# A change to a kernel

A Trainium2 kernel in Tile for eight cores. Each change is traced through the code before it is run; then its result is given, and at the end why.

## The inputs

From the reference program:

~~~python
kernel_name = 'mk_xattn_ffn_d1_seqx_r2_5c1a54'
~~~

The reference program's inputs, by name, type and shape, before any split over the cores:

~~~text
x: bfloat16 [2, 1024, 2048]
ctx_4096: bfloat16 [2, 2048, 2048]
L0_xattn_x1_scale: bfloat16 [1]
L0_xattn_x1_zp: bfloat16 [1]
L0_xattn_x2_scale: bfloat16 [1]
L0_xattn_x2_zp: bfloat16 [1]
L0_ffn_w_gate: bfloat16 [1024, 2048]
L0_ffn_s_wgate: bfloat16 [1024]
L0_ffn_w_up: bfloat16 [1024, 2048]
L0_ffn_s_wup: bfloat16 [1024]
L0_ffn_w_down: bfloat16 [2048, 1024]
L0_ffn_s_wdown: bfloat16 [2048]
L0_ffn_inv_gate: bfloat16 [2048]
L0_ffn_inv_up: bfloat16 [2048]
L0_ffn_inv_inter: bfloat16 [1024]
~~~

## The kernel

This version passes the check below.

~~~python
import concourse.bass as bass
import concourse.tile as tile
from concourse import mybir
from concourse.libnrt import (
    PhysicalAddress,
    get_dma_mask_from_physical,
    logical_to_physical_core_id,
)
from concourse.masks import make_identity
F32 = mybir.dt.float32
F16 = mybir.dt.float16
BF16 = mybir.dt.bfloat16
I16 = mybir.dt.int16
ALU = mybir.AluOpType
ACTF = mybir.ActivationFunctionType
GROUPS = [list(range(8))]
EPS = 1e-5
BIG = 1536.0
NT = 10
def input_shard_spec():
    eight = ("core_a", "core_b", "hbm")
    return {
        "x": ("core_a", ("core_b", "hbm"), None),
        "ctx_4096": ("core_a", None, None),
        "L0_ffn_w_gate": (eight, None),
        "L0_ffn_w_up": (eight, None),
        "L0_ffn_w_down": (eight, None),
    }
def kernel(tc, ins, outs):
    nc = tc.nc
    V, A, T, G = nc.vector, nc.scalar, nc.tensor, nc.gpsimd
    out = outs[0]
    x_d = ins["x"].rearrange("b s d -> (b s) d")
    ctx_d = ins["ctx_4096"].rearrange("b s d -> (b s) d")
    wg_d, wu_d, wd_d = ins["L0_ffn_w_gate"], ins["L0_ffn_w_up"], ins["L0_ffn_w_down"]
    out_v = out.rearrange("b s d -> (b s) d").rearrange("(r t p) c -> t p r c", r=8, t=2)
    P = tc.sbuf_pool(name="persist", bufs=1)
    TP = tc.psum_pool(name="tp", bufs=2)
    ACC = tc.psum_pool(name="acc", bufs=6)
    S4 = tc.sbuf_pool(name="s4", bufs=6)
    SM = tc.sbuf_pool(name="small", bufs=4)
    QT = tc.sbuf_pool(name="qt", bufs=4)
    WGU = tc.sbuf_pool(name="wgu", bufs=1)
    with tc.manual_schedule(), P as P, TP as TP, ACC as ACC, S4 as S4, SM as SM, QT as QT, WGU as WGU:
        bc = {}
        def row(t, n):
            w = t.shape[-1]
            G.memset(t[:, :].bitcast(F32), 0.0)
            nc.sync.dma_start(out=t[0:128:32, :], in_=ins["L0_ffn_" + n][:].unsqueeze(0).to_broadcast([4, w]))
        def spread(t):
            v = t[:, :].bitcast(F32)
            V.stream_shuffle(v, v, [0] * 32)
        x2 = [P.tile([128, 2048], F32, name=f"x2_{t}") for t in range(2)]
        x_t = [x2[t][:, 1024:2048].bitcast(BF16) for t in range(2)]
        for h in range(2):
            nc.sync.dma_start(out=x_t[0][:, h * 1024:(h + 1) * 1024], in_=x_d[0:128, h * 1024:(h + 1) * 1024])
        raw = P.tile([128, 4], BF16, name="rawsc")
        for i, n in enumerate(("x1_scale", "x2_scale", "x1_zp", "x2_zp")):
            nc.sync.dma_start(out=raw[:, i:i + 1], in_=ins["L0_xattn_" + n][:].unsqueeze(0).to_broadcast([128, 1]))
        nc.sync.dma_start(out=x_t[1], in_=x_d[128:256, :])
        rx0 = P.tile([128, 8192], BF16, name="rx0")
        rx1 = P.tile([128, 8192], BF16, name="rx1")
        ab = {}
        for i, n in enumerate(("inv_gate", "inv_up")):
            bc[n] = rx1[:, i * 2048:(i + 1) * 2048]
            ab[n] = rx1[:, (2 + i) * 2048:(3 + i) * 2048]
        id16 = P.tile([128, 128], F16, name="id16")
        idb = P.tile([128, 128], BF16, name="idb")
        make_identity(nc, idb[:])
        make_identity(nc, id16[:])
        half = P.tile([128, 1], F32, name="half")
        G.memset(half[:], -0.5)
        big = P.tile([128, 2], F32, name="big")
        G.memset(big[:, 0:1], BIG)
        G.memset(big[:, 1:2], -BIG)
        ones = P.tile([128, 1], F16, name="ones")
        G.memset(ones[:], 1.0)
        sc4 = P.tile([128, 4], F32, name="sc4")
        rs = P.tile([128, 2], F32, name="rs")
        nz1 = P.tile([128, 1], F32, name="nz1")
        s12 = P.tile([128, 1], F32, name="s12")
        nsz = P.tile([128, 1], F32, name="nsz")
        rs1, rs2 = rs[:, 0:1], rs[:, 1:2]
        z1, z2 = sc4[:, 2:3], sc4[:, 3:4]
        wps = TP.tile([128, 4, 128], F32, name="wps", tag="tps")
        for i in range(66):
            T.matmul(wps[:, 0, :], id16[:], id16[:], start=True, stop=True)
        rx0v = [rx0[:, i * 1024:(i + 1) * 1024] for i in range(8)]
        sh_g = [v.rearrange("p (k i) -> p k i", k=8) for v in rx0v[0:2]]
        sh_u = [v.rearrange("p (k i) -> p k i", k=8) for v in rx0v[2:4]]
        sh_d = [v.rearrange("p (a b c) -> p a b c", a=4, b=2) for v in rx0v[4:6]]
        rd = rx0v[6:8]
        def power(ve):
            r = SM.tile([128, 1], F32, name="rstd", tag="rstd")
            G.tensor_tensor(r[:], ve[:], half[:], ALU.pow)
            return r
        def stats_begin():
            return SM.tile([128, 4, 6], F32, name="st", tag="st")
        def stats_chunk(st, src, c):
            V.bn_stats(st[:, c, :], src[:, c * 512:(c + 1) * 512])
        def stats_end(st):
            mv = SM.tile([128, 2], F32, name="mv", tag="mv")
            V.bn_aggr(mv[:], st[:].rearrange("p a b -> p (a b)"))
            ve = SM.tile([128, 1], F32, name="ve", tag="ve")
            V.tensor_scalar(ve[:], mv[:, 1:2], EPS, None, ALU.add)
            return mv, power(ve)
        def transpose8(q, h, ident, dt):
            ps = TP.tile([128, 8, 128], dt, name="tps", tag="tps")
            for j in range(8):
                k = h * 8 + j
                T.transpose(ps[:, j, :], q[:, k * 128:(k + 1) * 128], ident[:])
            return ps
        x1T = [QT.tile([128, 16, 128], F16, name=f"x1T{t}", tag="qt") for t in range(2)]
        q1 = [S4.tile([128, 2048], F16, name=f"q1_{t}", tag="s4") for t in range(2)]
        def share(cc, sem, dst, src):
            return cc.remote_dma_broadcast_einops(dst, src, remote_sem=sem, repeat="R p c -> S p R c")
        def hs(h):
            return slice(h * 1024, (h + 1) * 1024)
        st = stats_begin()
        for c in range(4):
            stats_chunk(st, x_t[0], c)
        mv, rstd = stats_end(st)
        V.tensor_copy(sc4[:], raw[:])
        V.reciprocal(rs[:], sc4[:, 0:2])
        V.tensor_scalar(nz1[:], sc4[:, 2:3], -1.0, None, ALU.mult)
        V.tensor_tensor(s12[:], sc4[:, 0:1], sc4[:, 1:2], ALU.mult)
        V.scalar_tensor_tensor(nsz[:], s12[:], -1.0, sc4[:, 3:4], ALU.mult, ALU.mult)
        a0 = SM.tile([128, 1], F32, name="a", tag="a")
        b0 = SM.tile([128, 1], F32, name="b", tag="b")
        V.tensor_tensor(a0[:], rstd[:], rs1, ALU.mult)
        V.scalar_tensor_tensor(b0[:], mv[:, 0:1], a0[:, 0:1], z1, ALU.mult, ALU.subtract)
        def q1_p1(h, e=V):
            e.tensor_scalar(q1[0][:, hs(h)].bitcast(I16), x_t[0][:, hs(h)], a0[:, 0:1], b0[:, 0:1],
                            ALU.mult, ALU.subtract)
        def q1_p2(t, sl, e=V):
            e.tensor_scalar(q1[t][:, sl], q1[t][:, sl].bitcast(I16), 0.0, 255.0, ALU.max, ALU.min)
        sm1 = SM.tile([128, 2], F32, name="sm1", tag="sm1")
        nm1 = SM.tile([128, 1], F32, name="nm1", tag="nm1")
        ve1 = SM.tile([128, 1], F32, name="ve", tag="ve")
        A.activation(q1[1][:], x_t[1], ACTF.Identity, accum_out=sm1[:, 0:1])
        A.activation(nm1[:], sm1[:, 0:1], ACTF.Copy, scale=-1.0 / 2048)
        A.activation(q1[1][:], x_t[1], ACTF.Square, bias=nm1[:, 0:1], accum_out=sm1[:, 1:2])
        gW = [WGU.tile([128, 8, 8, 128], BF16, name=f"gw{p}") for p in range(2)]
        uW = [WGU.tile([128, 8, 8, 128], BF16, name=f"uw{p}") for p in range(2)]
        WS = (("g", "inv_gate"), ("u", "inv_up"))
        def ln2_head(t, st, meanwhile=None):
            mv, rstd = stats_end(st)
            if meanwhile:
                meanwhile()
            nb = SM.tile([128, 1], F32, name="nb", tag="b")
            V.scalar_tensor_tensor(nb[:], mv[:, 0:1], -1.0, rstd[:], ALU.mult, ALU.mult)
            xn = S4.tile([128, 2048], BF16, name="xn", tag="s4")
            an = S4.tile([128, 2048], BF16, name="an", tag="s4")
            A.activation(xn[:, hs(1)], x2[t][:, hs(1)], ACTF.Identity, scale=rstd[:, 0:1], bias=nb[:, 0:1])
            V.tensor_scalar(xn[:, hs(0)], x2[t][:, hs(0)], rstd[:, 0:1], nb[:, 0:1], ALU.mult, ALU.add)
            for h in range(2):
                V.tensor_scalar(an[:, hs(h)].bitcast(I16), xn[:, hs(h)].bitcast(I16), 0x7FFF, None, ALU.bitwise_and)
            return xn, an
        def ln2_scale(an, w, inv):
            q = S4.tile([128, 2048], F16, name="q2" + w, tag="s4")
            mx = SM.tile([128, 1], F32, name="mx", tag="mx")
            V.tensor_tensor_reduce(q[:].bitcast(BF16), an[:], ab[inv], 1.0, 0.0, ALU.mult, ALU.max, mx[:])
            sc = SM.tile([128, 1], F32, name="sc", tag="sc" + w)
            rq = SM.tile([128, 1], F32, name="rq", tag="rq")
            V.tensor_scalar(sc[:], mx[:], 1.0 / 127.0, 1e-8, ALU.mult, ALU.max)
            V.reciprocal(rq[:], sc[:])
            return q, sc, rq
        def ln2_q(xn, inv, q, rq, e1=G):
            for h in range(2):
                xs = S4.tile([128, 1024], F32, name="xs", tag="s4")
                (G, e1)[h].tensor_tensor(xs[:], xn[:, hs(h)], bc[inv][:, hs(h)], ALU.mult)
                A.activation(q[:, hs(h)].bitcast(I16), xs[:], ACTF.Copy, scale=rq[:, 0:1])
        def ln2_products(xn, inv, xs=None):
            xs = xs or [S4.tile([128, 1024], F32, name="xs", tag="s4")[:] for _ in range(2)]
            for h in range(2):
                G.tensor_tensor(xs[h], xn[:, hs(h)], bc[inv][:, hs(h)], ALU.mult)
            return xs
        def ln2_q_split(xs, q, rq):
            lo, hi = slice(0, 512), slice(512, 1024)
            A.activation(q[:, lo].bitcast(I16), xs[0][:, lo], ACTF.Copy, scale=rq[:, 0:1])
            V.tensor_scalar(q[:, hi].bitcast(I16), xs[0][:, hi], rq[:, 0:1], None, ALU.mult)
            A.activation(q[:, hs(1)].bitcast(I16), xs[1], ACTF.Copy, scale=rq[:, 0:1])
        def ln2_p2(q, hh=(0, 1)):
            for h in hh:
                V.tensor_copy(q[:, hs(h)], q[:, hs(h)].bitcast(I16))
        def ln2_t(q, qt, hh=(0, 1)):
            for h in hh:
                ps = transpose8(q, h, id16, F16)
                if h == 0:
                    V.tensor_copy(qt[:, 0:8, :], ps[:])
                else:
                    A.copy(qt[:, 8:16, :], ps[:])
        def new_qt(name):
            return QT.tile([128, 16, 128], F16, name=name, tag="qt")
        def mm_w(accs, qt, W, k, js):
            for j in js:
                T.matmul(accs[j][:], qt[:, k, :], W[k // 8][:, 4 * j:4 * j + 4, k % 8, :],
                         start=k == 0, stop=k == 15)
        def new_acc(n):
            return [ACC.tile([128, 512], F32, name="acc", tag="acc") for _ in range(n)]
        CP = tc.sbuf_pool(name="ctxp", bufs=1)
        with CP as CP:
            ctxA, ctxB = [None] * 16, [None] * 16
            def load(k, h):
                if h == 0 and k in (10, 12):
                    pair = S4.tile([128, 2048], F16, name="ctxP", tag="s4")
                    ctxA[k], ctxA[k + 1] = pair[:, 0:1024], pair[:, 1024:2048]
                if h == 0:
                    if not 10 <= k <= 13:
                        ctxA[k] = CP.tile([128, 1024], F16, name="ctxA", tag="ctxA", bufs=10)
                    ct = ctxA[k]
                else:
                    ct = CP.tile([128, 1024], F16, name=f"ctxB{k}")
                    ctxB[k] = ct
                nc.sync.dma_start(out=ct[:].bitcast(BF16), in_=ctx_d[k * 128:(k + 1) * 128, hs(h)])
            def p1(k, h, on_act):
                ct = (ctxA if h == 0 else ctxB)[k]
                r, i = ct[:].bitcast(BF16), ct[:].bitcast(I16)
                if on_act:
                    A.activation(i, r, ACTF.Identity, scale=rs2, bias=z2)
                else:
                    V.tensor_scalar(i, r, rs2, z2, ALU.mult, ALU.add)
            def p2(k, h):
                ct = (ctxA if h == 0 else ctxB)[k]
                V.tensor_scalar(ct[:], ct[:].bitcast(I16), 255.0, 0.0, ALU.min, ALU.max)
            def quant(k, h, on_act):
                p1(k, h, on_act)
                p2(k, h)
            acc0 = [ACC.tile([128, 512], F32, name="acc", tag="acc") for _ in range(4)]
            acc1 = [ACC.tile([128, 512], F32, name="acc", tag="acc") for _ in range(2)]
            def xmm(t, k, cs):
                acc = (acc0, acc1)[t]
                for c in cs:
                    src = ctxA[k] if c < 2 else ctxB[k]
                    T.matmul(acc[c][:], x1T[t][:, k, :], src[:, (c % 2) * 512:(c % 2 + 1) * 512],
                             start=k == 0, stop=k == (15 if t or c > 1 else 14))
            for k in range(2):
                load(k, 0)
                load(k, 1)
            q1_p1(0)
            q1_p1(1, G)
            q1_p2(0, hs(0))
            p1(0, 0, False)
            p2(0, 0)
            ps = transpose8(q1[0], 0, id16, F16)
            V.tensor_scalar(x1T[0][:, 0:8, :], ps[:], z1, None, ALU.subtract)
            p1(0, 1, False)
            p2(0, 1)
            def aabs(n):
                V.tensor_scalar(ab[n].bitcast(I16), bc[n].bitcast(I16), 0x7FFF, None, ALU.bitwise_and)
            on_act_b = (10, 12, 14, 15)
            def loads(k):
                if k < NT:
                    load(k, 0)
                    load(k, 1)
                elif k == NT:
                    for kk in range(NT, 16):
                        load(kk, 0)
            t1_next = 0
            def t1_mm(n):
                nonlocal t1_next
                for _ in range(n):
                    xmm(1, t1_next, range(2))
                    t1_next += 1
            def quant_slab(k, acts):
                for h in range(2):
                    p1(k, h, h in acts)
                for h in (1, 0):
                    p2(k, h)
            def keep_warm(n):
                for _ in range(n):
                    T.matmul(acc1[0][:, 0:128], id16[:], id16[:], start=True, stop=True)
            loads(2)
            loads(3)
            keep_warm(14)
            xmm(0, 0, range(4))
            keep_warm(14)
            p1(1, 0, False)
            V.tensor_scalar(ve1[:], sm1[:, 1:2], 1.0 / 2048, EPS, ALU.mult, ALU.add)
            r1 = power(ve1)
            q1_p2(0, hs(1), G)
            p1(1, 1, True)
            p2(1, 0)
            a1 = SM.tile([128, 1], F32, name="a", tag="a")
            b1 = SM.tile([128, 1], F32, name="b", tag="b")
            p2(1, 1)
            xmm(0, 1, range(4))
            loads(4)
            V.tensor_tensor(a1[:], r1[:], rs1, ALU.mult)
            V.scalar_tensor_tensor(b1[:], nm1[:], a1[:, 0:1], z1, ALU.mult, ALU.add)
            def q1_1(h):
                A.activation(q1[1][:, hs(h)].bitcast(I16), x_t[1][:, hs(h)], ACTF.Identity,
                             scale=a1[:, 0:1], bias=b1[:, 0:1])
            q1_1(0)
            p1(2, 0, False)
            p1(2, 1, False)
            p2(2, 0)
            p2(2, 1)
            xmm(0, 2, range(4))
            loads(5)
            p1(3, 0, True)
            q1_1(1)
            p1(3, 1, False)
            q1_p2(1, hs(0))
            tx = transpose8(q1[1], 0, id16, F16)
            p2(3, 1)
            p2(3, 0)
            V.tensor_scalar(x1T[1][:, 0:8, :], tx[:], z1, None, ALU.subtract)
            xmm(0, 3, range(4))
            t1_mm(3)
            loads(6)
            quant_slab(4, (0,))
            q1_p2(1, hs(1))
            xmm(0, 4, range(4))
            tx = transpose8(q1[1], 1, id16, F16)
            t1_mm(1)
            loads(7)
            quant_slab(5, (0,))
            xmm(0, 5, range(4))
            ps = transpose8(q1[0], 1, id16, F16)
            t1_mm(1)
            for k in range(6, NT):
                loads(k + 2)
                quant_slab(k, (0,))
                if k == 6:
                    A.activation(x1T[1][:, 8:16, :], tx[:], ACTF.Identity, bias=nz1[:, 0:1])
                if k == 7:
                    A.activation(x1T[0][:, 8:16, :], ps[:], ACTF.Identity, bias=nz1[:, 0:1])
                xmm(0, k, range(4))
                t1_mm(1)
            for k in range(NT, 16, 2):
                load(k, 1)
                load(k + 1, 1)
                p1(k, 0, True)
                p1(k + 1, 0, False)
                p2(k + 1, 0)
                p2(k, 0)
                xmm(0, k + 1, (0, 1))
                xmm(0, k, (0, 1))
                t1_mm(1)
            for src, at in ((wg_d, 0), (wu_d, 2048)):
                nc.sync.dma_start_transpose(out=rx0[:, at:at + 2048].rearrange("p (k i) -> p k i", k=16), in_=src[:, :])
            nc.sync.dma_start(out=bc["inv_gate"], in_=ins["L0_ffn_inv_gate"][:].unsqueeze(0).to_broadcast([128, 2048]))
            for i in range(2):
                nc.sync.dma_start(out=rd[i], in_=wd_d[i * 128:(i + 1) * 128, :])
            row(bc["inv_up"], "inv_up")
            def evac_x2(t, c, acc):
                sl = slice(c * 512, (c + 1) * 512)
                V.scalar_tensor_tensor(x2[t][:, sl], acc[:], s12[:, 0:1], x_t[t][:, sl], ALU.mult, ALU.add)
            st0 = stats_begin()
            for k in range(NT, 16):
                quant(k, 1, k in on_act_b)
                if k in (13, 14):
                    evac_x2(0, k - 13, acc0[k - 13])
                if k == 15:
                    stats_chunk(st0, x2[0], 0)
                    stats_chunk(st0, x2[0], 1)
                xmm(0, k, (2,))
                for kk in {13: (10, 11), 14: (12,), 15: (13, 14, 15)}.get(k, ()):
                    xmm(0, kk, (3,))
            COL = tc.collective(replica_groups=GROUPS, alternate_barrier_sems=True,
                                shared_outs=[w[:] for w in gW + uW], sems=8)
            cc = COL.__enter__()
            def share_w(i, w, sh):
                ks = slice(i % 2 * 4, i % 2 * 4 + 4)
                dst = w[:, :, ks, :]
                inc = share(cc, cc.sems[i], dst.rearrange("p r k i -> p r (k i)"),
                            sh[:, ks, :].rearrange("p k i -> p (k i)"))
                return i, inc, dst
            incs = [share_w(i, gW[i // 2], sh_g[i // 2]) for i in range(4)]
            def down_shard():
                for p in range(2):
                    ps = TP.tile([128, 4, 2, 128], BF16, name="tps", tag="tps")
                    for j in range(4):
                        for i in range(2):
                            T.transpose(ps[:, j, i, :], rd[i][:, (p * 4 + j) * 128:(p * 4 + j + 1) * 128], idb[:])
                    A.copy(sh_d[p], ps[:])
            beta = []
            def betas():
                for t in range(2):
                    pr = TP.tile([128, 1], F32, name="pr", tag="tps")
                    for k in range(16):
                        T.matmul(pr[:], x1T[t][:, k, :], ones[:], start=k == 0, stop=k == 15)
                    bt = P.tile([128, 1], F32, name=f"beta{t}")
                    A.activation(bt[:], pr[:], ACTF.Copy, scale=nsz[:, 0:1])
                    beta.append(bt)
            def evac_t1(*cs):
                for c in cs:
                    evac_x2(1, c, acc1[c])
                    stats_chunk(st1, x2[1], c)
            t1_mm(16 - t1_next)
            for c in (2, 3):
                evac_x2(0, c, acc0[c])
                stats_chunk(st0, x2[0], c)
                acc1.append(ACC.tile([128, 512], F32, name="acc", tag="acc"))
            xn0, an0 = ln2_head(0, st0, lambda: aabs("inv_gate"))
            for k in range(16):
                xmm(1, k, (2,))
            qg0, sg0, rqg0 = ln2_scale(an0, "g", "inv_gate")
            ln2_q_split(ln2_products(xn0, "inv_gate"), qg0, rqg0)
            ln2_p2(qg0, (0,))
            st1 = stats_begin()
            for k in range(12):
                xmm(1, k, (3,))
            evac_x2(1, 0, acc1[0])
            ln2_p2(qg0, (1,))
            tg0 = new_qt("tg0")
            ln2_t(qg0, tg0, (0,))
            for k in range(12, 16):
                xmm(1, k, (3,))
        DN = tc.sbuf_pool(name="dn", bufs=1)
        S2 = tc.sbuf_pool(name="s2p", bufs=4)
        with DN as DN, S2 as S2:
            dW = [DN.tile([128, 8, 1024], BF16, name=f"dn{p}") for p in range(2)]
            for n, w in (("s_wgate", 1024), ("s_wup", 1024), ("inv_inter", 1024), ("s_wdown", 2048)):
                bc[n] = DN.tile([128, w], BF16, name="bc_" + n)
            def bc_load(*names):
                for n in names:
                    w = bc[n].shape[-1]
                    nc.sync.dma_start(out=bc[n][:], in_=ins["L0_ffn_" + n][:].unsqueeze(0).to_broadcast([128, w]))
            def js_(j):
                return slice(j * 512, (j + 1) * 512)
            def inter_g(acc, sc):
                r = []
                for j in range(2):
                    g = S2.tile([128, 512], F32, name="g", tag="s2")
                    V.scalar_tensor_tensor(g[:], acc[j][:], sc[:, 0:1], bc["s_wgate"][:, js_(j)], ALU.mult, ALU.mult)
                    A.activation(g[:], g[:], ACTF.Silu)
                    r.append(g)
                return r
            def inter_pre(gs, sc):
                for j in range(2):
                    V.scalar_tensor_tensor(gs[j][:], gs[j][:], sc[:, 0:1], bc["s_wup"][:, js_(j)], ALU.mult, ALU.mult)
            def inter_begin():
                it = S4.tile([128, 1024], F32, name="it", tag="s4")
                mx = SM.tile([128, 4], F32, name="mx2", tag="mx2")
                return it, mx, [], {}
            def inter_u(state, accs, gs, *pieces):
                it, mx, done, us = state
                ps = []
                for acc, (lo, hi) in zip(accs, pieces):
                    j, a, b = lo // 512, lo % 512, (hi - 1) % 512 + 1
                    if j not in us:
                        us[j] = S2.tile([128, 512], F32, name="u", tag="s2")
                    u = us[j]
                    src = acc[:, 0:hi - lo]
                    V.tensor_tensor(u[:, a:b], src, gs[j][:, a:b], ALU.mult)
                    ps.append((lo, hi, u[:, a:b], it[:, lo:hi].bitcast(BF16)[:, 0:hi - lo]))
                for lo, hi, u, ib in ps:
                    V.tensor_scalar(ib, u, 10.0, -10.0, ALU.min, ALU.max)
                for lo, hi, u, ib in ps:
                    V.tensor_tensor(u, ib, bc["inv_inter"][:, lo:hi], ALU.mult)
                for lo, hi, u, ib in ps:
                    V.tensor_reduce(mx[:, len(done):len(done) + 1], u, mybir.AxisListType.X, ALU.max,
                                    apply_absolute_value=True)
                    done.append(lo)
            def inter_scale(state):
                it, mx, done, us = state
                sc = SM.tile([128, 1], F32, name="sci", tag="sci")
                rq = SM.tile([128, 1], F32, name="rq", tag="rq")
                V.tensor_reduce(sc[:], mx[:, 0:len(done)], mybir.AxisListType.X, ALU.max)
                V.tensor_scalar(sc[:], sc[:], 1.0 / 127.0, 1e-8, ALU.mult, ALU.max)
                V.reciprocal(rq[:], sc[:])
                qq = QT.tile([128, 16, 128], F16, name="qi", tag="qt")
                return sc, rq, qq, qq[:, 8:16, :].rearrange("p a b -> p (a b)")
            def inter_q(state, q, rq):
                us = state[3]
                V.tensor_scalar(q[:, js_(0)], us[0][:], rq[:, 0:1], BIG, ALU.mult, ALU.add)
                A.activation(q[:, js_(1)], us[1][:], ACTF.Identity, scale=rq[:, 0:1], bias=big[:, 0:1])
            def inter_t(q, qt, between=None):
                ps = []
                for h in range(2):
                    ps.append(TP.tile([128, 4, 128], F16, name="tps", tag="tps"))
                    for j in range(4):
                        T.transpose(ps[h][:, j, :], q[:, (h * 4 + j) * 128:(h * 4 + j + 1) * 128], id16[:])
                if between:
                    between()
                V.tensor_scalar(qt[:, 0:4, :], ps[0][:], BIG, None, ALU.subtract)
                A.activation(qt[:, 4:8, :], ps[1][:], ACTF.Identity, bias=big[:, 1:2])
            bc_load("s_wgate", "s_wup", "inv_inter")
            row(bc["s_wdown"], "s_wdown")
            incs += [share_w(4 + i, uW[i // 2], sh_u[i // 2]) for i in range(4)]
            ln2_t(qg0, tg0, (1,))
            stats_chunk(st1, x2[1], 0)
            for i, inc, dst in incs:
                cc.wait_inc(cc.sems[i], inc, acquire=[dst])
            spread(bc["inv_up"])
            A.activation(ab["inv_up"], bc["inv_up"], ACTF.Abs)
            acc = new_acc(2)
            for k in range(4):
                mm_w(acc, tg0, gW, k, (0, 1))
            down_shard()
            for k in range(4, 8):
                mm_w(acc, tg0, gW, k, (0, 1))
            betas()
            evac_t1(1)
            qu0, su0, rqu0 = ln2_scale(an0, "u", "inv_up")
            ln2_q(xn0, "inv_up", qu0, rqu0)
            for c in (2, 3):
                evac_x2(1, c, acc1[c])
                if c == 2:
                    stats_chunk(st1, x2[1], c)
                ln2_p2(qu0, (c - 2,))
            for k in range(8, 12):
                mm_w(acc, tg0, gW, k, (0, 1))
            tu0 = new_qt("tu0")
            ln2_t(qu0, tu0, (0,))
            for k in range(12, 14):
                mm_w(acc, tg0, gW, k, (0, 1))
            ln2_t(qu0, tu0, (1,))
            stats_chunk(st1, x2[1], 3)
            xn1, an1 = ln2_head(1, st1)
            for k in range(14, 16):
                mm_w(acc, tg0, gW, k, (0, 1))
            A.activation(half[:], half[:], ACTF.Silu)
            qg1, sg1, rqg1 = ln2_scale(an1, "g", "inv_gate")
            ln2_q_split(ln2_products(xn1, "inv_gate"), qg1, rqg1)
            accg = acc
            acc = new_acc(2)
            for k in range(12):
                mm_w(acc, tu0, uW, k, (0, 1))
            COL.__exit__(None, None, None)
            COL2 = tc.collective(replica_groups=GROUPS, alternate_barrier_sems=True,
                                 shared_outs=[d[:] for d in dW], sems=2)
            with COL2 as cc:
                incs = [share(cc, cc.sems[p], dW[p][:], sh_d[p].rearrange("p a b c -> p (a b c)"))
                        for p in range(2)]
                for p in range(2):
                    cc.wait_inc(cc.sems[p], incs[p], acquire=[dW[p][:]])
            xsu = ln2_products(xn1, "inv_up", [bc["inv_gate"].bitcast(F32), ab["inv_gate"].bitcast(F32)])
            xb = P.tile([128, 256], F32, name="xb")
            G.tensor_scalar(xb[:], x2[0][:, 1536:1792], beta[0][:, 0:1], None, ALU.add)
            ln2_p2(qg1, (0,))
            ln2_p2(qg1, (1,))
            tg1 = new_qt("tg1")
            ln2_t(qg1, tg1, (0,))
            for j in range(2):
                for k in range(12, 16):
                    mm_w(acc, tu0, uW, k, (j,))
                if j == 0:
                    ln2_t(qg1, tg1, (1,))
            gs0 = inter_g(accg, sg0)
            spread(bc["s_wdown"][:, hs(0)])
            inter_pre(gs0, su0)
            i0 = inter_begin()
            inter_u(i0, acc, gs0, (0, 512), (512, 1024))
            si0, rq0, ti0, q0 = inter_scale(i0)
            inter_q(i0, q0, rq0)
            spread(bc["s_wdown"][:, hs(1)])
            accg = new_acc(2)
            for j in range(2):
                for k in range(16):
                    mm_w(accg, tg1, gW, k, (j,))
                    if (j, k) == (1, 12):
                        inter_t(q0, ti0)
            qu1, su1, rqu1 = ln2_scale(an1, "u", "inv_up")
            for h in range(2):
                A.activation(qu1[:, hs(h)].bitcast(I16), xsu[h], ACTF.Copy, scale=rqu1[:, 0:1])
            tu1 = new_qt("tu1")
            def slots(w, n):
                return w.rearrange("p (r c) -> p r c", c=n)
            PARTS = [[], []]
            for t, widths in ((0, (512, 512, 256, 256, 256, 256)), (1, (256,) * 8)):
                bufs = ([w[:].rearrange("p a k c -> p (a k c)") for w in gW], [rx0[:], rx1[:]])[t]
                at = 0
                for w in widths:
                    b = bufs[at // 1024][:, at % 1024 * 8:(at % 1024 + w) * 8]
                    PARTS[t].append((slice(at, at + w), slots(b, w)))
                    at += w
            ob = [S4.tile([128, 2048], BF16, name=f"ob{t}", tag="s4") for t in range(2)]
            def down(t, i, qt, sc, cc, e=V):
                tmp = down_mm(t, i, qt, sc)
                down_send(t, i, tmp, cc, e)
            def down_on_pool(t, i, qt, sc, cc):
                sl, r = PARTS[t][i]
                tmp = S2.tile([128, 512], F32, name="otmp", tag="s2")
                o = tmp[:, 0:sl.stop - sl.start]
                a = down_acc(t, i, qt)
                A.activation(o, a[:, 0:sl.stop - sl.start], ACTF.Copy, scale=sc[:, 0:1])
                G.tensor_tensor(o, o, bc["s_wdown"][:, sl], ALU.mult)
                G.tensor_tensor(ob[t][:, sl], o, xb[:], ALU.add)
                send(t, i, cc)
            def down_acc(t, i, qt):
                sl, r = PARTS[t][i]
                n = sl.stop - sl.start
                a = new_acc(1)[0]
                for k in range(8):
                    v = dW[k // 4][:].rearrange("p r (k h) -> p r k h", k=4)
                    c0 = sl.start // 256
                    T.matmul(a[:, 0:n], qt[:, k, :], v[:, c0:c0 + n // 256, k % 4, :], start=k == 0, stop=k == 7)
                return a
            def down_mm(t, i, qt, sc, evac=True):
                sl, r = PARTS[t][i]
                n = sl.stop - sl.start
                a = down_acc(t, i, qt)
                tmp = S2.tile([128, 512], F32, name="otmp", tag="s2")
                def ev():
                    V.scalar_tensor_tensor(tmp[:, 0:n], a[:, 0:n], sc[:, 0:1], bc["s_wdown"][:, sl], ALU.mult, ALU.mult)
                if evac:
                    ev()
                    return tmp
                return tmp, ev
            def down_send(t, i, tmp, cc, e=V):
                sl, r = PARTS[t][i]
                n = sl.stop - sl.start
                e.scalar_tensor_tensor(ob[t][:, sl], tmp[:, 0:n], beta[t][:, 0:1], x2[t][:, sl], ALU.add, ALU.add)
                send(t, i, cc)
            def send(t, i, cc):
                sl, r = PARTS[t][i]
                sem, local = cc.sems[len(PARTS[0]) * t + i], cc.sems[-1]
                last = t == 1 and i == len(PARTS[1]) - 1
                for arm in tc.SwitchCoreId([mybir.EngineType.Pool, mybir.EngineType.SP]):
                    rank = arm.logical % 8
                    base = arm.logical - rank
                    dst = logical_to_physical_core_id(base, arm.node_id_4, trn_type="TRN2")
                    if rank:
                        pa = PhysicalAddress.from_phys(dst)
                        mask = get_dma_mask_from_physical(arm.pa.phys, dst)
                        cc.remote_dma_fused([bass.RemoteDMATransfer(
                            dma_engine_mask=mask,
                            srcs=[ob[t][:, sl]],
                            dsts=[bass.Dst(r[:, rank, :], rid=pa.rid, pnc=pa.pnc, write_sem=sem.sem)])],
                            local_sem=local)
                        if last:
                            cc.wait_inc(local, sum(map(len, PARTS)) * bin(mask).count("1"), acquire_for_writing=[o[:] for o in ob],
                                        block_collective=True)
                    else:
                        if not t and not i:
                            cc.wait_entry_barrier(synchronizes=[p[1] for ps in PARTS for p in ps])
                        n = 0
                        for q in range(1, 8):
                            src = logical_to_physical_core_id(base + q, arm.node_id_4, trn_type="TRN2")
                            n += bin(get_dma_mask_from_physical(src, dst)).count("1")
                        nc.sync.dma_start(out=out_v[t, :, 0, sl], in_=ob[t][:, sl])
                        cc.wait_inc(sem, n, acquire=[r])
                        nc.sync.dma_start(out=out_v[t, :, 1:, sl], in_=r[:, 1:, :])
            with tc.collective(replica_groups=GROUPS, alternate_barrier_sems=True,
                               shared_outs=[w[:] for w in gW + [rx0, rx1]], sems=sum(map(len, PARTS)) + 1) as cc:
                down(0, 0, ti0, si0, cc)
                tmp, ev = down_mm(0, 1, ti0, si0, False)
                ln2_p2(qu1, (0,))
                ev()
                ln2_p2(qu1, (1,))
                down_send(0, 1, tmp, cc)
                mids = [(2,) + down_mm(0, 2, ti0, si0, False)]
                ln2_t(qu1, tu1)
                mids.append((3,) + down_mm(0, 3, ti0, si0, False))
                gs1 = inter_g(accg, sg1)
                for i, tmp, ev in mids:
                    ev()
                    down_send(0, i, tmp, cc)
                inter_pre(gs1, su1)
                acc = new_acc(3)
                i1 = inter_begin()
                for k in range(16):
                    mm_w(acc, tu1, uW, k, (0,))
                inter_u(i1, acc[0:1], gs1, (0, 512))
                for h, (b0, b1) in enumerate(((4, 6), (6, 8))):
                    for k in range(16):
                        T.matmul(acc[1 + h][:, 0:(b1 - b0) * 128], tu1[:, k, :],
                                 uW[k // 8][:, b0:b1, k % 8, :], start=k == 0, stop=k == 15)
                    inter_u(i1, acc[1 + h:2 + h], gs1, (b0 * 128, b1 * 128))
                down_on_pool(0, 4, ti0, si0, cc)
                a3 = down_acc(0, 5, ti0)
                tmp = S2.tile([128, 512], F32, name="otmp", tag="s2")
                o = tmp[:, 0:256]
                A.activation(o, a3[:, 0:256], ACTF.Copy, scale=si0[:, 0:1])
                G.tensor_tensor(o, o, bc["s_wdown"][:, PARTS[0][5][0]], ALU.mult)
                si1, rq1, ti1, q1i = inter_scale(i1)
                us = i1[3]
                for a, b in ((0, 256), (256, 512)):
                    V.tensor_scalar(q1i[:, a:b], us[0][:, a:b], rq1[:, 0:1], BIG, ALU.mult, ALU.add)
                V.tensor_scalar(q1i[:, 512:640], us[1][:, 0:128], rq1[:, 0:1], BIG, ALU.mult, ALU.add)
                A.activation(q1i[:, 640:1024], us[1][:, 128:512], ACTF.Identity, scale=rq1[:, 0:1], bias=big[:, 0:1])
                ps = [TP.tile([128, 4, 128], F16, name="tps", tag="tps")[:, 0:2, :] for _ in range(2)]
                ps += [a[:, 0:128].bitcast(F16).rearrange("p (a b) -> p a b", a=2) for a in new_acc(2)]
                for j in range(8):
                    T.transpose(ps[j // 2][:, j % 2, :], q1i[:, j * 128:(j + 1) * 128], id16[:])
                for j in range(3):
                    V.tensor_scalar(ti1[:, 2 * j:2 * j + 2, :], ps[j], BIG, None, ALU.subtract)
                A.activation(ti1[:, 6:8, :], ps[3], ACTF.Identity, bias=big[:, 1:2])
                down_send(0, 5, tmp, cc)
                for i in range(len(PARTS[1])):
                    down(1, i, ti1, si1, cc)
~~~

## The check

Each version is built for the chip and then run in the instruction-level simulator with its race detector on. The run must end, and the outputs must be finite and agree with the reference within bounds. A version can fail by a data race, a semaphore race, a deadlock, NaN or inf, wrong values, a read of memory that it has not written, or a refusal by the build. The simulator fills memory that was never written with NaN and refuses most reads of bytes that still belong to an earlier tile. Tile gives a tile its slot at its first write; tiles of one tag take their slots in the order in which the code first writes them, while other ready work may be reordered; a deadlock over slots is found when the kernel is built.

## Change 1, to the kernel above

~~~diff
--- before.py
+++ after.py
@@ -435,6 +435,21 @@
                 it = S4.tile([128, 1024], F32, name="it", tag="s4")
                 mx = SM.tile([128, 4], F32, name="mx2", tag="mx2")
                 return it, mx, [], {}
+            def inter_u1(state, acc, gs, lo, hi):
+                it, mx, done, us = state
+                j, a, b, n = lo // 512, lo % 512, (hi - 1) % 512 + 1, hi - lo
+                if j not in us:
+                    us[j] = S2.tile([128, 512], F32, name="u", tag="s2")
+                u = us[j][:, a:b]
+                ib = it[:, lo:hi].bitcast(BF16)[:, 0:n]
+                ua = it[:, lo:hi].bitcast(BF16)[:, n:2 * n]
+                V.tensor_tensor(u, acc[:, 0:n], gs[j][:, a:b], ALU.mult)
+                V.tensor_scalar(ib, u, 10.0, -10.0, ALU.min, ALU.max)
+                G.tensor_tensor(u, ib, bc["inv_inter"][:, lo:hi], ALU.mult)
+                V.tensor_scalar(ua.bitcast(I16), ib.bitcast(I16), 0x7FFF, None, ALU.bitwise_and)
+                V.tensor_tensor_reduce(ua, ua, ab["inv_up"][:, lo:hi], 1.0, 0.0, ALU.mult, ALU.max,
+                                       mx[:, len(done):len(done) + 1])
+                done.append(lo)
             def inter_u(state, accs, gs, *pieces):
                 it, mx, done, us = state
                 ps = []
@@ -454,11 +469,13 @@
                     V.tensor_reduce(mx[:, len(done):len(done) + 1], u, mybir.AxisListType.X, ALU.max,
                                     apply_absolute_value=True)
                     done.append(lo)
-            def inter_scale(state):
+            def inter_scale(state, between=None):
                 it, mx, done, us = state
                 sc = SM.tile([128, 1], F32, name="sci", tag="sci")
                 rq = SM.tile([128, 1], F32, name="rq", tag="rq")
                 V.tensor_reduce(sc[:], mx[:, 0:len(done)], mybir.AxisListType.X, ALU.max)
+                if between:
+                    between()
                 V.tensor_scalar(sc[:], sc[:], 1.0 / 127.0, 1e-8, ALU.mult, ALU.max)
                 V.reciprocal(rq[:], sc[:])
                 qq = QT.tile([128, 16, 128], F16, name="qi", tag="qt")
@@ -556,6 +573,7 @@
             qu1, su1, rqu1 = ln2_scale(an1, "u", "inv_up")
             for h in range(2):
                 A.activation(qu1[:, hs(h)].bitcast(I16), xsu[h], ACTF.Copy, scale=rqu1[:, 0:1])
+            A.activation(ab["inv_up"][:, 0:1024], bc["inv_inter"][:], ACTF.Abs)
             tu1 = new_qt("tu1")
             def slots(w, n):
                 return w.rearrange("p (r c) -> p r c", c=n)
@@ -571,15 +589,6 @@
             def down(t, i, qt, sc, cc, e=V):
                 tmp = down_mm(t, i, qt, sc)
                 down_send(t, i, tmp, cc, e)
-            def down_on_pool(t, i, qt, sc, cc):
-                sl, r = PARTS[t][i]
-                tmp = S2.tile([128, 512], F32, name="otmp", tag="s2")
-                o = tmp[:, 0:sl.stop - sl.start]
-                a = down_acc(t, i, qt)
-                A.activation(o, a[:, 0:sl.stop - sl.start], ACTF.Copy, scale=sc[:, 0:1])
-                G.tensor_tensor(o, o, bc["s_wdown"][:, sl], ALU.mult)
-                G.tensor_tensor(ob[t][:, sl], o, xb[:], ALU.add)
-                send(t, i, cc)
             def down_acc(t, i, qt):
                 sl, r = PARTS[t][i]
                 n = sl.stop - sl.start
@@ -654,19 +663,21 @@
                 i1 = inter_begin()
                 for k in range(16):
                     mm_w(acc, tu1, uW, k, (0,))
-                inter_u(i1, acc[0:1], gs1, (0, 512))
+                inter_u1(i1, acc[0], gs1, 0, 512)
                 for h, (b0, b1) in enumerate(((4, 6), (6, 8))):
                     for k in range(16):
                         T.matmul(acc[1 + h][:, 0:(b1 - b0) * 128], tu1[:, k, :],
                                  uW[k // 8][:, b0:b1, k % 8, :], start=k == 0, stop=k == 15)
-                    inter_u(i1, acc[1 + h:2 + h], gs1, (b0 * 128, b1 * 128))
-                down_on_pool(0, 4, ti0, si0, cc)
+                    inter_u1(i1, acc[1 + h], gs1, b0 * 128, b1 * 128)
+                tmp4, ev4 = down_mm(0, 4, ti0, si0, False)
                 a3 = down_acc(0, 5, ti0)
                 tmp = S2.tile([128, 512], F32, name="otmp", tag="s2")
                 o = tmp[:, 0:256]
                 A.activation(o, a3[:, 0:256], ACTF.Copy, scale=si0[:, 0:1])
+                si1, rq1, ti1, q1i = inter_scale(i1, ev4)
+                G.tensor_tensor(ob[0][:, PARTS[0][4][0]], tmp4[:, 0:256], xb[:], ALU.add)
+                send(0, 4, cc)
                 G.tensor_tensor(o, o, bc["s_wdown"][:, PARTS[0][5][0]], ALU.mult)
-                si1, rq1, ti1, q1i = inter_scale(i1)
                 us = i1[3]
                 for a, b in ((0, 256), (256, 512)):
                     V.tensor_scalar(q1i[:, a:b], us[0][:, a:b], rq1[:, 0:1], BIG, ALU.mult, ALU.add)
~~~

### Trace

1. The diff, hunk by hunk.
 - New `inter_u1`: touches `it` (tag s4), `us[j]` and `gs[j]` (tag s2), PSUM `acc`, `bc["inv_inter"]`, `ab["inv_up"]` and `mx`. It uses V and G.
 - `inter_scale` gains `between`, called after the max reduce.
 - New ACT instruction: `A.activation(ab["inv_up"][:, 0:1024], bc["inv_inter"][:], ACTF.Abs)`, before the last collective.
 - `down_on_pool` is removed.
 - In the last collective, `inter_u` becomes `inter_u1` for three pieces: 0:512, 512:768 and 768:1024. Part (0,4) is evacuated by `ev4` inside `inter_scale`, then added on Pool with `xb` and sent.

2. Views in `inter_u1`. `it` is F32 [128,1024]. For lo=0, hi=512, the bitcast gives 1024 BF16 elements: `ib` takes 0:512 and `ua` takes 512:1024. For 512:768, n=256, and `ib` and `ua` split 512 elements; 768:1024 is the same. Nothing overlaps or runs past the tile. `a:b` is 0:512, then 0:256, then (1023 % 512)+1 = 512, so 256:512. `mx` has 4 columns and 3 are used; `inter_scale` reads `mx[:, 0:len(done)]` = 0:3, all written.

3. Operand legality. `G.tensor_tensor(u, ib, bc["inv_inter"]...)` has three SBUF operands, so the rule that GpSimd cannot touch PSUM (the Trainium skill, PSUM page) is kept. `V.tensor_tensor(u, acc, gs)` has one PSUM input. The 0x7FFF mask runs on I16 views, the form that `ln2_head` uses. `tensor_tensor_reduce` writes `ua` over its own first input at the same element positions, without a shift. Pool overwrites `u` after V has read it to make `ib`; both are tracked accesses of one tile, so semaphores order them. The mask reads only `ib`, which Pool also only reads.

4. Values. The old max is |ib·inv_inter| in F32. The new one is |ib|·|inv_inter|, equal in magnitude, with the product also stored as BF16. `ln2_scale` uses the same form. At worst the scale moves by a BF16 rounding, so no large error comes from here.

5. Slots of tag s2 (4). `gs1` holds two, `us[0]` and `us[1]` two more. The part 5 `tmp` is first written by the ACT copy, before `ev4` writes `tmp4`. The part 5 `tmp` can take the slot of `gs1[0]`, last read by piece 0, and `tmp4` that of `gs1[1]`, last read by piece 768:1024. Both reads precede in code and wait on neither tile. The later `otmp` of `down(1, 0)` needs a slot freed by `q1i` or a send. No cycle forms.

6. Slots of tag acc (6). `acc` takes 3, part 4 one, part 5 one; the two from `new_acc(2)` bring the count to 7. The first is released by piece 0's V read. `ev4` reads part 4's accumulator inside `inter_scale`, ahead of the transposes. No cycle.

7. Part (0,4). `PARTS[0][4][0]` is 1536:1792, as 512+512+256+256 = 1536. `xb` is `x2[0][:, 1536:1792]` plus `beta[0]`, 256 wide. `ev4` gives a·sc·s_wdown in `tmp4[:, 0:256]`. The sum equals what the removed helper computed. `send(0, 4)` still precedes `send(0, 5)` and still occurs once, so `len` of the parts, 6+8=14, agrees with the local wait. No wait left with the removed block.

8. Who owns the bytes of `ab["inv_up"]`? The dictionary is filled by `ab[n] = rx1[:, (2 + i) * 2048:(3 + i) * 2048]`; with i=1 that is `rx1[:, 6144:8192]`. The new Abs writes `rx1[:, 6144:7168]`. Its earlier reader is `ln2_scale(an1, "u", "inv_up")`, just before it, a tracked WAR. The source `bc["inv_inter"]` was loaded by `bc_load` and already used for i0. The bytes are thus written before the first new read.

9. Does anything else write those bytes afterwards? `PARTS[1]` uses `[rx0[:], rx1[:]]` with widths (256,)*8. First trip: at=0, buffer rx0, columns 0:2048. Middle trip: i=4, at=1024, rx1 columns 0:2048. Last trip: i=7, at=1792, `at % 1024 * 8` = 6144, so rx1 columns 6144:8192. That is exactly `ab["inv_up"]`. Slots are 256 wide per rank, so ranks 1, 2 and 3 of part (1,7) land in 6400:7168, inside the new table 6144:7168. Rank 0's slot, 6144:6400, is not written remotely.

10. When may remote ranks write there? The last collective lists `shared_outs=[w[:] for w in gW + [rx0, rx1]]`. Rank 0 runs `cc.wait_entry_barrier(synchronizes=[p[1] for ps in PARTS for p in ps])` at `if not t and not i`, that is in `send(0, 0)` from `down(0, 0, ti0, si0, cc)`. The list contains the part (1,7) view. In the last collective the receive buffers on rank 0 are offered to the peers. The new reads `V.tensor_tensor_reduce(ua, ua, ab["inv_up"][:, lo:hi], ...)` come inside it, for lo=0, 512 and 768.

11. Is the remote write ordered after rank 0's read by another route? On rank 1, `send(1, 7)` issues `remote_dma_fused` with `srcs=[ob[t][:, sl]]` and `dsts` in `r[:, rank, :]`. It depends on rank 1's own `ob[1]` and on the entry barrier. Rank 1 waits only on its own `local` afterwards. Between the barrier and `send(1, 7)` rank 0 signals nothing to rank 1: rank 0's arm does only local stores and `cc.wait_inc(sem, n, acquire=[r])`. That acquire orders the store of `out_v` after the write; it does not order the peer's write after the V read. V's read on rank 0 and rank 1's DMA into `rx1[:, 6400:6656]` are therefore unordered. Rank 1 would have to run ahead of rank 0 by the rest of `inter_u1`, `inter_scale` and eight downs for the bytes to change in time, but no semaphore forbids it.

12. Is this already present before the change? The other rx1 users are `xsu` (`bc["inv_gate"]` and `ab["inv_gate"]`), read by `A.activation(qu1...)` before the `with tc.collective`, and the `ab["inv_up"]` read in `ln2_scale`, also before it. Inside the last collective the old `inter_u` reads only `bc["inv_inter"]`, a DN tile. `gW` is last read by `accg` before it, and `uW` is not in `shared_outs`. The local read after the entry barrier is new.

13. Could the barrier signal be pushed behind the new reads? It synchronises accesses that exist when it is traced, and the reads are traced later. Rank 0's `send(0, 0)` store and wait do not involve V's later work. Nothing printed moves it.

14. Weighing. Steps 2 to 7 leave shapes, slots, values and sends sound. Step 11 leaves the `tensor_tensor_reduce` read on rank 0 against the remote write of part (1,7), with no ordering on any schedule. Actual timing would probably leave the values right, so a race report comes ahead of wrong values. A builder check on local use of a shared output is possible but not visible in the printed lines. The forecast is a data race on `rx1`.

Verdict before the run: it fails with a data race (chance of passing: 7 in 100).

### Result

The version failed with a data race.

~~~text
concourse.bass_interp.WorkerRaceCondition: Worker process crashed during simulation: 1 (exit code 1)
Worker 1 raised bass_rust.RaceCondition: Multi-core race on rx1_128: prior op issued by core 0, current op issued by core 1 (detected on core 0)
WRITE(rx1_128) without proper synchronization with prior op READ(rx1_128) which is core 0 DVE instruction #166, but this WRITE is only synchronized with core 0 DVE instructions through #147.
Prior Instruction I-3764 : DVE TENSOR_TENSOR_REDUCE_MULT_MAX wait:S[DVE_88]>=161 out=[dt.bfloat16@it_3741_set+512:[[2048, 128], [1, 512]], dt.float32@mx2_3742_set:[[4, 128], [1, 1]]] in=[dt.bfloat16@it_3741_set+512:[[2048, 128], [1, 512]], dt.bfloat16@rx1_128_set+6144:[[8192, 128], [1, 512]], 0, 1] isa_opcode=174 verify=True op_name=TENSOR_TENSOR_REDUCE_MULT_MAX rd1_en=True subdim=0 shape=CustomDveShape.TTSS imm2=0.0 row=1 perf_max=0 stateful=False  layer=timed_kernel
Current Instruction I-9736 :  PL RemoteDMAHostgenTriggerAnt wait:S[monotonic_255]>=R[Pool_monotonic_255_cnt] out=[dt.bfloat16@rx1_128_set+6400:[[8192, 128], [1, 256]]] in=[dt.bfloat16@ob1_1029_set+1792:[[2048, 128], [1, 256]]] local_sem_update=SyncUpdate(sync_type='semaphore', id=102, ant_name='collective_1_88', update_mode='sem-add-imm', update_value=16, update_reg=None) dma_engine_masks=[65535] alu_ops=[0] n_srcs=[1] n_dsts=[1] dst_core_ids=[4] dst_routing_ids=[0] dst_write_sems=[101] dst_write_sem_names=['collective_0_88'] src_core_ids=[256] src_read_sems=[256] src_read_sem_names=['']  laye [cut]
Prior Instruction Traceback:
File "kernel.py", line 666, in kernel
inter_u1(i1, acc[0], gs1, 0, 512)
File "kernel.py", line 450, in inter_u1
V.tensor_tensor_reduce(ua, ua, ab["inv_up"][:, lo:hi], 1.0, 0.0, ALU.mult, ALU.max,
~~~

## Trying a fix

Step 11 found this fault. DVE instruction #166, I-3764, on core 0 reads 512 columns at rx1+6144; core 1's I-9736 writes 256 at rx1+6400, synchronized only through #147. The table needs bytes outside `shared_outs`; a `DN` tile supplies them and keeps the early Pool sends.

~~~diff
--- before.py
+++ after.py
@@ -415,4 +415,5 @@
             for n, w in (("s_wgate", 1024), ("s_wup", 1024), ("inv_inter", 1024), ("s_wdown", 2048)):
                 bc[n] = DN.tile([128, w], BF16, name="bc_" + n)
+            ab["inv_inter"] = DN.tile([128, 1024], BF16, name="ab_inv_inter")[:]
             def bc_load(*names):
                 for n in names:
@@ -448,5 +449,5 @@
                 G.tensor_tensor(u, ib, bc["inv_inter"][:, lo:hi], ALU.mult)
                 V.tensor_scalar(ua.bitcast(I16), ib.bitcast(I16), 0x7FFF, None, ALU.bitwise_and)
-                V.tensor_tensor_reduce(ua, ua, ab["inv_up"][:, lo:hi], 1.0, 0.0, ALU.mult, ALU.max,
+                V.tensor_tensor_reduce(ua, ua, ab["inv_inter"][:, lo:hi], 1.0, 0.0, ALU.mult, ALU.max,
                                        mx[:, len(done):len(done) + 1])
                 done.append(lo)
@@ -574,5 +575,5 @@
             for h in range(2):
                 A.activation(qu1[:, hs(h)].bitcast(I16), xsu[h], ACTF.Copy, scale=rqu1[:, 0:1])
-            A.activation(ab["inv_up"][:, 0:1024], bc["inv_inter"][:], ACTF.Abs)
+            A.activation(ab["inv_inter"], bc["inv_inter"][:], ACTF.Abs)
             tu1 = new_qt("tu1")
             def slots(w, n):
~~~

All three reduces now read local bytes that no peer writes, so the last `rx1` reads precede the entry barrier. Space is the risk: `DN` and `S2` grow from 51,200 to 53,248 bytes per partition, exactly what `CP` took there before (20,480 + 32,768), so the peak should not rise. Slots and sends stay as built. A second fault behind the first, perhaps in values from the BF16 maximum, is possible but unlikely. Chance of passing: 88 in 100.

The patched version passed the check.

The run confirms that moving the table into `DN` removes the race and that the pools still fit; nothing ran on a chip. It cures the fault and gives up only 2,048 bytes per partition. The patch moves no send, but "keeps the early Pool sends" overstates it: change 1 had already moved `send(0, 4)` from before `inter_scale` to after it in the code. "the last `rx1` reads precede the entry barrier" holds for table reads alone; the stores from `r[:, 1:, :]` come later. No other place needs mending.

## Why change 1 failed

A local read of a local table in a shared buffer must be ordered before a peer's write of the same bytes. For the tables in `rx1` only the entry barrier gives that order, and before the change every table read there was traced ahead of it.

On a chip, only the checker objects as far as the evidence goes: core 1 sends part (1,7) after the same `inter_u1` work and eight downs, so it would have to run far ahead, although no semaphore forbids that (not run).

The trace in hindsight. The forecast was right, and by the real cause. Steps 9 to 11 decided it.

Step 12 is false in "The other rx1 users are `xsu` (`bc["inv_gate"]` and `ab["inv_gate"]`)". `bc["inv_up"]`, which is `rx1[:, 2048:4096]`, is also read, by `ln2_products(xn1, "inv_up", ...)`. That read too is traced before the last collective, so the conclusion stands.

Step 13 rested on a guess about how the barrier is traced; the message's "through #147" bears it out. The patched version passed with the slots, values and sends of the change in place, which settles those doubts for the simulator. No second fault showed.

To carry over. When a new local table is placed in a buffer that also serves as a collective's receive area, compute the receive slots' columns and, where they overlap the table, check that every local access of the table is ordered before the peers' writes. Where nothing else gives that order, the access has to be traced before the `with tc.collective` that lists the buffer in `shared_outs`.
